# Filler transposes on the tensor engine at the seam between the two phases and in the second turn

A Trainium2 kernel in raw Bass, reviewed for correctness before it was run.

## The reference

~~~python
import numpy as np
import jax
import jax.numpy as jnp
def _softmax(x, axis=-1):
    return jax.nn.softmax(x, axis=axis)
def _gelu(x):
    return jax.nn.gelu(x, approximate=True)
def _silu(x):
    return jax.nn.silu(x)
def _sigmoid(x):
    return jax.nn.sigmoid(x)
def _layernorm(x, axis=-1, eps=1e-05):
    m = jnp.mean(x, axis=axis, keepdims=True)
    v = jnp.var(x, axis=axis, keepdims=True)
    return (x - m) / jnp.sqrt(v + eps)
def _scatter_add(tgt, idx, src, axis=0):
    return tgt.at[idx].add(src)
def _segment_sum(src, seg, n):
    return jax.ops.segment_sum(src, seg, n)
kernel_name = 'mk_gps_d1_gnn_r8_305a37'
def setup_inputs(seed: int=0):
    np.random.seed(seed)
    _w = jnp.asarray
    def _rec_inputs():
        import jax
        import jax.numpy as jnp
        _gk = jax.random.key(seed)
        x = -0.0003713 + 1 * jax.random.normal(jax.random.fold_in(_gk, 1), (12500, 256), jnp.float32)
        src = jax.random.randint(jax.random.fold_in(_gk, 2), (200000,), 0, 12500, jnp.int32)
        dst = jnp.minimum((12500 * jax.random.uniform(jax.random.fold_in(_gk, 3), (200000,)) ** 2.0).astype(jnp.int32), 99999)
        _o = jnp.argsort(dst, stable=True)
        src = src[_o]
        dst = dst[_o]
        return (x, src, dst)
    x, src, dst = _rec_inputs()
    def _L0_gnn_setup():
        import jax, jax.numpy as jnp
        import numpy as np
        N, IN_CH, HEADS, OUT_CH, E = (6250, 256, 4, 64, 100000)
        key = jax.random.key(seed)
        k1, k2, k3, k4, k5 = jax.random.split(key, 5)
        x = jax.random.normal(k1, (N, IN_CH), dtype=jnp.float32)
        edge_index = jax.random.randint(k2, (2, E), 0, N, dtype=jnp.int64)
        bw = float(np.sqrt(6.0 / (IN_CH + HEADS * OUT_CH)))
        ba = float(np.sqrt(6.0 / (HEADS + OUT_CH)))
        weight = jax.random.uniform(k3, (IN_CH, HEADS * OUT_CH), jnp.float32, -bw, bw)
        attn_l = jax.random.uniform(k4, (HEADS, OUT_CH), jnp.float32, -ba, ba)
        attn_r = jax.random.uniform(k5, (HEADS, OUT_CH), jnp.float32, -ba, ba)
        return {'x': x, 'edge_index': edge_index, 'weight': weight, 'attn_l': attn_l, 'attn_r': attn_r}
    _L0_gnn_all = _L0_gnn_setup()
    _L0_gnn_in = {k: v for k, v in _L0_gnn_all.items() if k in ('weight', 'attn_l', 'attn_r')}
    del _L0_gnn_all
    def _L0_mix_setup():
        import jax, jax.numpy as jnp
        import numpy as np
        NHEAD = 8
        ATT_EPS = 1e-06
        LN_EPS = 1e-05
        def _layernorm(x, g, b):
            mu = jnp.mean(x, axis=-1, keepdims=True)
            var = jnp.mean(jnp.square(x - mu), axis=-1, keepdims=True)
            return (x - mu) * jax.lax.rsqrt(var + LN_EPS) * g + b
        key = jax.random.key(seed)
        ks = jax.random.split(key, 7)
        N, L, C = (4, 2048, 256)
        s = 1.0 / np.sqrt(C)
        return {'x': jax.random.normal(ks[0], (N, L, C), jnp.float32), 'Wq': jax.random.normal(ks[1], (C, C), jnp.float32) * s, 'Wk': jax.random.normal(ks[2], (C, C), jnp.float32) * s, 'Wv': jax.random.normal(ks[3], (C, C), jnp.float32) * s, 'Wm': jax.random.normal(ks[4], (C, C), jnp.float32) * s, 'W1': jax.random.normal(ks[5], (2 * C, 2 * C), jnp.float32) * (1.0 / np.sqrt(2 * C)), 'W2': jax.random.normal(ks[6], (2 * C, C), jnp.float32) * (1.0 / np.sqrt(2 * C)), 'g1': jnp.ones((C,), jnp.float32), 'b1': jnp.zeros((C,), jnp.float32), 'g2': jnp.ones((C,), jnp.float32), 'b2': jnp.zeros((C,), jnp.float32)}
    _L0_mix_all = _L0_mix_setup()
    _L0_mix_in = {k: v for k, v in _L0_mix_all.items() if k in ('Wq', 'Wk', 'Wv', 'Wm', 'W1', 'W2', 'g1', 'b1', 'g2', 'b2')}
    del _L0_mix_all
    def _L0_ffn_setup():
        import jax, jax.numpy as jnp
        import numpy as np
        B, A = (512, 8)
        IN, OUT = (256, 256)
        SH1, SH2 = (256, 128)
        EH1, EH2 = (128, 64)
        E, TOPK = (4, 2)
        def _shared_mlp(x, W1, b1, W2, b2, W3, b3):
            h = jax.nn.relu(x @ W1 + b1)
            h = jax.nn.relu(h @ W2 + b2)
            return h @ W3 + b3
        def _experts_mlp(x, eW1, eb1, eW2, eb2, eW3, eb3):
            h = jax.nn.relu(jnp.einsum('baf,efh->ebah', x, eW1) + eb1[:, None, None, :])
            h = jax.nn.relu(jnp.einsum('ebah,ehg->ebag', h, eW2) + eb2[:, None, None, :])
            o = jnp.einsum('ebag,ego->ebao', h, eW3) + eb3[:, None, None, :]
            return jnp.moveaxis(o, 0, -1)
        key = jax.random.key(seed)
        ks = jax.random.split(key, 16)
        s = 0.05
        return {'x': jax.random.normal(ks[0], (B, A, IN), jnp.float32), 'sW1': jax.random.normal(ks[1], (IN, SH1), jnp.float32) * s, 'sb1': jnp.zeros((SH1,), jnp.float32), 'sW2': jax.random.normal(ks[2], (SH1, SH2), jnp.float32) * s, 'sb2': jnp.zeros((SH2,), jnp.float32), 'sW3': jax.random.normal(ks[3], (SH2, OUT), jnp.float32) * s, 'sb3': jnp.zeros((OUT,), jnp.float32), 'eW1': jax.random.normal(ks[4], (E, IN, EH1), jnp.float32) * s, 'eb1': jnp.zeros((E, EH1), jnp.float32), 'eW2': jax.random.normal(ks[5], (E, EH1, EH2), jnp.float32) * s, 'eb2': jnp.zeros((E, EH2), jnp.float32), 'eW3': jax.random.normal(ks[6], (E, EH2, OUT), jnp.float32) * s, 'eb3': jnp.zeros((E, OUT), jnp.float32), 'gW': jax.random.normal(ks[7], (IN, E), jnp.float32) * s, 'gb': jnp.zeros((E,), jnp.float32)}
    _L0_ffn_all = _L0_ffn_setup()
    _L0_ffn_in = {k: v for k, v in _L0_ffn_all.items() if k in ('sW1', 'sb1', 'sW2', 'sb2', 'sW3', 'sb3', 'eW1', 'eb1', 'eW2', 'eb2', 'eW3', 'eb3', 'gW', 'gb')}
    del _L0_ffn_all
    return {'x': x, 'src': src, 'dst': dst, 'L0_gnn_weight': _L0_gnn_in['weight'], 'L0_gnn_attn_l': _L0_gnn_in['attn_l'], 'L0_gnn_attn_r': _L0_gnn_in['attn_r'], 'L0_mix_Wq': _L0_mix_in['Wq'], 'L0_mix_Wk': _L0_mix_in['Wk'], 'L0_mix_Wv': _L0_mix_in['Wv'], 'L0_mix_Wm': _L0_mix_in['Wm'], 'L0_mix_W1': _L0_mix_in['W1'], 'L0_mix_W2': _L0_mix_in['W2'], 'L0_mix_g1': _L0_mix_in['g1'], 'L0_mix_b1': _L0_mix_in['b1'], 'L0_mix_g2': _L0_mix_in['g2'], 'L0_mix_b2': _L0_mix_in['b2'], 'L0_ffn_sW1': _L0_ffn_in['sW1'], 'L0_ffn_sb1': _L0_ffn_in['sb1'], 'L0_ffn_sW2': _L0_ffn_in['sW2'], 'L0_ffn_sb2': _L0_ffn_in['sb2'], 'L0_ffn_sW3': _L0_ffn_in['sW3'], 'L0_ffn_sb3': _L0_ffn_in['sb3'], 'L0_ffn_eW1': _L0_ffn_in['eW1'], 'L0_ffn_eb1': _L0_ffn_in['eb1'], 'L0_ffn_eW2': _L0_ffn_in['eW2'], 'L0_ffn_eb2': _L0_ffn_in['eb2'], 'L0_ffn_eW3': _L0_ffn_in['eW3'], 'L0_ffn_eb3': _L0_ffn_in['eb3'], 'L0_ffn_gW': _L0_ffn_in['gW'], 'L0_ffn_gb': _L0_ffn_in['gb']}
def reference(x, src, dst, L0_gnn_weight, L0_gnn_attn_l, L0_gnn_attn_r, L0_mix_Wq, L0_mix_Wk, L0_mix_Wv, L0_mix_Wm, L0_mix_W1, L0_mix_W2, L0_mix_g1, L0_mix_b1, L0_mix_g2, L0_mix_b2, L0_ffn_sW1, L0_ffn_sb1, L0_ffn_sW2, L0_ffn_sb2, L0_ffn_sW3, L0_ffn_sb3, L0_ffn_eW1, L0_ffn_eb1, L0_ffn_eW2, L0_ffn_eb2, L0_ffn_eW3, L0_ffn_eb3, L0_ffn_gW, L0_ffn_gb):
    import jax
    import jax.numpy as jnp
    def _L0_gnn_ref(x, edge_index, weight, attn_l, attn_r):
        import jax, jax.numpy as jnp
        import numpy as np
        N, IN_CH, HEADS, OUT_CH, E = (6250, 256, 4, 64, 100000)
        heads, out_ch = attn_l.shape
        n = x.shape[0]
        xt = jnp.matmul(x, weight).reshape(-1, heads, out_ch)
        row, col = (edge_index[0], edge_index[1])
        alpha_l = jnp.einsum('ehd,hd->eh', xt[row], attn_l)
        alpha_r = jnp.einsum('ehd,hd->eh', xt[col], attn_r)
        alpha = jax.nn.softmax(jax.nn.leaky_relu(alpha_l + alpha_r, 0.01), axis=1)
        tmp = jnp.einsum('nh,nhd->nd', alpha[:n], xt[col[:n]])
        out = jnp.broadcast_to(tmp[:, None, :], (n, heads, out_ch))
        return out.reshape(n, heads * out_ch)
    def _L0_mix_ref(x, Wq, Wk, Wv, Wm, W1, W2, g1, b1, g2, b2):
        import jax, jax.numpy as jnp
        import numpy as np
        NHEAD = 8
        ATT_EPS = 1e-06
        LN_EPS = 1e-05
        def _layernorm(x, g, b):
            mu = jnp.mean(x, axis=-1, keepdims=True)
            var = jnp.mean(jnp.square(x - mu), axis=-1, keepdims=True)
            return (x - mu) * jax.lax.rsqrt(var + LN_EPS) * g + b
        N, L, C = x.shape
        H = NHEAD
        D = C // H
        q = (x @ Wq).reshape(N, L, H, D)
        k = (x @ Wk).reshape(N, L, H, D)
        v = (x @ Wv).reshape(N, L, H, D)
        Q = jax.nn.elu(q) + 1.0
        K = jax.nn.elu(k) + 1.0
        v = v / L
        KV = jnp.einsum('nshd,nshv->nhdv', K, v)
        Z = 1.0 / (jnp.einsum('nlhd,nhd->nlh', Q, K.sum(axis=1)) + ATT_EPS)
        msg = jnp.einsum('nlhd,nhdv,nlh->nlhv', Q, KV, Z) * L
        msg = msg.reshape(N, L, C) @ Wm
        msg = _layernorm(msg, g1, b1)
        h = jnp.concatenate([x, msg], axis=-1) @ W1
        h = jax.nn.relu(h) @ W2
        msg = _layernorm(h, g2, b2)
        return x + msg
    def _L0_ffn_ref(x, sW1, sb1, sW2, sb2, sW3, sb3, eW1, eb1, eW2, eb2, eW3, eb3, gW, gb):
        import jax, jax.numpy as jnp
        import numpy as np
        B, A = (512, 8)
        IN, OUT = (256, 256)
        SH1, SH2 = (256, 128)
        EH1, EH2 = (128, 64)
        E, TOPK = (4, 2)
        def _shared_mlp(x, W1, b1, W2, b2, W3, b3):
            h = jax.nn.relu(x @ W1 + b1)
            h = jax.nn.relu(h @ W2 + b2)
            return h @ W3 + b3
        def _experts_mlp(x, eW1, eb1, eW2, eb2, eW3, eb3):
            h = jax.nn.relu(jnp.einsum('baf,efh->ebah', x, eW1) + eb1[:, None, None, :])
            h = jax.nn.relu(jnp.einsum('ebah,ehg->ebag', h, eW2) + eb2[:, None, None, :])
            o = jnp.einsum('ebag,ego->ebao', h, eW3) + eb3[:, None, None, :]
            return jnp.moveaxis(o, 0, -1)
        all_out = _experts_mlp(x, eW1, eb1, eW2, eb2, eW3, eb3)
        shared = _shared_mlp(x, sW1, sb1, sW2, sb2, sW3, sb3)
        gates = jax.nn.softmax(x @ gW + gb, axis=-1)
        topv, topi = jax.lax.top_k(gates, TOPK)
        topw = jax.nn.softmax(topv, axis=-1)
        sel = jnp.take_along_axis(all_out, topi[:, :, None, :], axis=-1)
        gated = jnp.sum(sel * topw[:, :, None, :], axis=-1)
        return shared + gated
    edge_index = jnp.stack([src, dst])
    xn = _layernorm(x, axis=-1)
    x = x + _L0_gnn_ref(xn, edge_index, L0_gnn_weight, L0_gnn_attn_l, L0_gnn_attn_r) + _L0_mix_ref(xn[None], L0_mix_Wq, L0_mix_Wk, L0_mix_Wv, L0_mix_Wm, L0_mix_W1, L0_mix_W2, L0_mix_g1, L0_mix_b1, L0_mix_g2, L0_mix_b2)[0]
    x = x + _L0_ffn_ref(_layernorm(x, axis=-1)[None], L0_ffn_sW1, L0_ffn_sb1, L0_ffn_sW2, L0_ffn_sb2, L0_ffn_sW3, L0_ffn_sb3, L0_ffn_eW1, L0_ffn_eb1, L0_ffn_eW2, L0_ffn_eb2, L0_ffn_eW3, L0_ffn_eb3, L0_ffn_gW, L0_ffn_gb)[0]
    return x
_drawn_inputs = setup_inputs
def setup_inputs(seed=0):
    import zlib
    import numpy as np
    out = dict(_drawn_inputs(seed))
    spreads = {'L0_mix_g1': (1.0, 0.2),
     'L0_mix_b1': (0.0, 0.1),
     'L0_mix_g2': (1.0, 0.2),
     'L0_mix_b2': (0.0, 0.1),
     'L0_ffn_sb1': (0.0, 0.8),
     'L0_ffn_sb2': (0.0, 0.445),
     'L0_ffn_sb3': (0.0, 0.1),
     'L0_ffn_eb1': (0.0, 0.8),
     'L0_ffn_eb2': (0.0, 0.8),
     'L0_ffn_eb3': (0.0, 0.286),
     'L0_ffn_gb': (0.0, 0.8)}
    factors = {'L0_ffn_eW1': 3.066, 'L0_ffn_eW2': 2.679}
    for name, (base, spread) in spreads.items():
        noise = np.random.default_rng([zlib.crc32(name.encode()), seed]).standard_normal(out[name].shape)
        drawn = base * np.exp(spread * noise) if base else spread * noise
        out[name] = jnp.asarray(drawn.astype(out[name].dtype))
    for name, factor in factors.items():
        out[name] = (out[name] * factor).astype(out[name].dtype)
    return out
~~~

## The kernel before

This version passed the check below.

Parts that the change does not touch are left out, as marked.

~~~python
import math
from contextlib import ExitStack
import concourse.bass as bass
from concourse import mybir
F32 = mybir.dt.float32
F32R = mybir.dt.float32r
I32 = mybir.dt.int32
ALU = mybir.AluOpType
ACT = mybir.ActivationFunctionType
AXX = mybir.AxisListType.X
N_NODES = 12500
C = 256
HEADS, HEAD_CH = 4, 64
MIX_HEADS, MIX_CH = 8, 32
EXPERTS, TOPK = 4, 2
LN_EPS, ATT_EPS = 1e-5, 1e-6
P = 128
R = 128
T = 4
GR = R * T
NG = -(-N_NODES // GR)
LAST_T = 2
LAST_R = (N_NODES - (NG - 1) * GR) // LAST_T
LAST_AT = (NG - 1) * GR
CK = C // P
BANK = 512
LINE, HALF_LINE = 64, 32
FIRST = 2
WIDE, HELD, KEYS, KEYS_HELD = 2, 3, 1, 2
XT_W = C + HEADS
XA_W = XT_W + HEADS
KX_W = C + 2
XA_PITCH = KX_PITCH = 320
QUAD = 32
PARTS = (0, 8, 16)
# ... lines 36 to 38 left out
W_AT, W_TOTAL = {}, 0
# ... lines 40 to 43 left out
SEMAPHORES = (
    "base", "den", "den_rows", "dx", "e1_mm", "e1_relu", "e2_hi", "e2_lo", "e2_mm", "e2_relu", "e2g",
    "g_hi", "g_mm", "g_split", "gt", "gt_mm", "gw_hi", "gw_mm", "gw_split", "gate_rows", "gates", "gath0", "gath1", "gb", "gnn", "gnn0", "gw", "h_lo", "h_mm", "h_relu", "hb_mm", "ident", "lg", "lg_mm", "lt_mm",
    "idx0", "idx1", "k_exp", "kden", "k_hi", "k_mm", "k_split", "kf", "kvT", "kv_mm", "kx", "kxT", "kxs", "kxt_mm", "mT",
    "mT_hi", "m_mm", "masks", "mt", "mv_x1", "mv_y", "mv_z", "out", "out_mm", "p1_act",
# ... lines 49 to 54 left out
FIRST_LOADS, LATER_LOADS = 3, 27
def gps_layer(nc, A):
    ctx = ExitStack()
    with ctx:
        used = [FIRST]
        def sb(name, shape, dt=F32, stack=ctx, side=None):
            lines = -(-4 * math.prod(shape[1:]) // LINE)
            off = 0 if side is None else (side - used[0]) % 4
            if off:
                stack.enter_context(nc.sbuf_tensor(name + "_side", [P, off * LINE // 4], F32))
                used[0] += off
            made = stack.enter_context(nc.sbuf_tensor(name, shape, dt))
            if -(-4 * math.prod(shape[1:]) // HALF_LINE) % 2:
                stack.enter_context(nc.sbuf_tensor(name + "_fill", [P, HALF_LINE // 4], F32))
            used[0] += lines
            return made
        S = {name: ctx.enter_context(nc.semaphore("s_" + name)) for name in SEMAPHORES}
        def tiles(g):
            return LAST_T if isinstance(g, int) and g == NG - 1 else T
        def nodes(g):
            return LAST_R if isinstance(g, int) and g == NG - 1 else R
        def pair_of(pair, t):
            return (2 * pair, 2 * pair + 1) if t == T else (pair,)
        def xn_done(groups):
            return T * (NG - 1) + LAST_T if isinstance(groups, int) and groups == NG else T * groups
        def due(count):
            return not isinstance(count, int) or count > 0
        table_xt = nc.dram_tensor("table_xt", [N_NODES, XT_W], F32)
        table_al = nc.dram_tensor("table_al", [N_NODES, HEADS], F32)
# ... lines 84 to 89 left out
        xT_hi_rows = nc.dram_tensor("xT_hi_table", [NG, P, CK * GR], F32).ap()
        xT_lo_rows = nc.dram_tensor("xT_lo_table", [NG, P, CK * GR], F32).ap()
        rn_rows = nc.dram_tensor("rn_table", [NG, R, 2 * T], F32).ap()
# ... lines 93 to 95 left out
        src_rows, dst_rows = [
            (A[name][0:LAST_AT].rearrange("(g p j) -> g p j", p=R, j=T),
             A[name][LAST_AT:N_NODES].rearrange("(p j) -> p j", j=LAST_T)) for name in ("src", "dst")]
        ident = sb("ident", [P, P])
        w_hi = sb("w_hi", [P, W_TOTAL], F32R, side=WIDE)
        w_lo = sb("w_lo", [P, W_TOTAL], F32R, side=WIDE)
# ... lines 102 to 128 left out
        LX, LM, LY, LZ = (0, 4), 1, 2, 3
# ... lines 130 to 214 left out
        psum = ctx.enter_context(nc.psum_tensor("psum", [P, 8, BANK], F32))
# ... lines 216 to 223 left out
        def wslice(t, name, chunk, lo=0, n=None):
            at, cols = W_AT[name]
            at += chunk * cols + lo
            return t[:, at:at + (cols if n is None else n)]
        def w1_message(t):
            at = W_AT["W1"][0] + 2 * BANK
            return t[:, at:at + CK * BANK].rearrange("p (c n) -> p c n", c=CK)
        def split_mm(pe, out, w, x, first, last):
            (wh, wl), (xh, xl) = w, x
# ... lines 233 to 245 left out
        def in_two(dma, out, in_, sem, rows=R):
            at = (rows - 1) // 16 * 16
            dma.dma_start(out[0:at], in_[0:at]).then_inc(S[sem], 16)
            dma.dma_start(out[at:rows], in_[at:rows]).then_inc(S[sem], 16)
        def load_idx(sp, v, par):
            n, t = nodes(v), tiles(v)
            for k, of in enumerate((src_rows, dst_rows)):
                sp.dma_start(idx[par][0:n, k, 0:t], group_of(of, v)).then_inc(S[f"idx{par}"], 16)
        def wr(name, chunks):
            at, cols = W_AT[name]
            return w_raw[:, at:at + chunks * cols].rearrange("p (c n) -> p c n", c=chunks)
        def rows_of(name):
            return A[name].rearrange("(c p) n -> p c n", p=P)
# ... lines 259 to 268 left out
        def _(sp):
# ... lines 270 to 295 left out
            def load_weights(v):
# ... lines 297 to 332 left out
                elif v in (15, 16, 17):
                    at = PARTS[v - 15]
                    load(ob_raw[at:at + EXPERTS, :], A["L0_ffn_eb3"])
                    load(ob_raw[at + EXPERTS:at + EXPERTS + 1, :], A["L0_ffn_sb3"].rearrange("(o n) -> o n", o=1))
            def phase1(v, par):
                if not isinstance(v, int) or v + 3 < NG:
                    sp.wait_ge(S["xn1"], xn_done(v + 2))
                    load_x(v + 3, 1 - par, "x")
                elif v + 2 <= NG:
                    sp.wait_ge(S["xn1"], xn_done(v + 2))
                    load_x((v + 3) % 2, (v + 3) % 2, "y")
                    load_idx(sp, (v + 3) % 2, (v + 3) % 2)
                if isinstance(v, int) and v == NG - 3:
                    sp.wait_ge(S["xo0"], 4 * dma16(NG - 3, 0))
                    load_xT(0, 0)
                    load_rn(0, 0)
                if isinstance(v, int) and v == NG - 2:
                    sp.wait_ge(S["xo1"], 4 * dma16(NG - 2, 1))
                    load_rn(1, 1)
# ... lines 352 to 357 left out
            for v in range(NG):
                phase1(v, v % 2)
                load_weights(v)
            sp.wait_ge(S["tab0"], 64 * ((NG + 1) // 2))
# ... lines 362 to 368 left out
            sp.dma_start(gb_bc[:], A["L0_ffn_gb"].partition_broadcast(R)).then_inc(S["gw"], 16)
            def phase2(i, par, a=True, c=True, more=True, next_xT=True):
                if next_xT:
                    sp.wait_ge(S["xT_free"], i)
                    load_xT(i + 1, 1 - par)
                if a and more:
                    sp.wait_ge(S[f"gath{par}"], 8 * dma16(i, par))
                    load_idx(sp, i + 2, par)
                if c:
                    if due(i - 1):
                        sp.wait_ge(S["out"], i - 1)
                    in_two(sp, out_rows[0][i - 2], flat(xmid[par]), f"st{par}")
                if a and more:
                    sp.wait_ge(S["t"], i + 1)
                    load_x(i + 2, par, "y")
                    load_rn(i + 2, par)
            sp.wait_ge(S["gath0"], 8 * dma16(0, 0))
            load_idx(sp, 2, 0)
            sp.wait_ge(S["xT_free"], 1)
            load_xT(2, 0)
            sp.wait_ge(S["gath1"], 8 * dma16(1, 1))
            load_idx(sp, 3, 1)
            for i in range(2):
                sp.wait_ge(S["t"], i + 1)
                load_x(i + 2, i, "y")
                load_rn(i + 2, i)
            steps(sp, phase2, 2, NG - 4)
            for i in range(NG - 4, NG - 2):
                phase2(i, i % 2)
            for i in range(NG - 2, NG + 1):
                phase2(i, i % 2, a=i < NG, more=False, next_xT=i + 1 < NG)
            for pair in range(2):
                cols = slice(pair * C, (pair + 1) * C)
                sp.wait_ge(S["t_out"], pair + 1)
                in_two(sp, out_rows[1][:, cols], flat(xmid[0])[:, cols], "st0", LAST_R)
            sp.wait_ge(S["st0"], 32 * ((NG + 1) // 2) + 32)
            sp.wait_ge(S["st1"], 32 * (NG // 2))
        @block.tensor
        def _(pe):
            def transposes(src, b, done, norm=None, before=0, t=T):
                for j in range(t):
                    if norm is not None:
                        pe.wait_ge(S[norm], before + j + 1)
                    for c in range(CK):
                        last = pe.transpose(psum[:, b + c, j * R:(j + 1) * R], src[:, j, c * P:(c + 1) * P],
                                            ident[0:R, 0:R])
                last.then_inc(S[done], 1)
            def tile(t, c, j):
                return t[:, c, j * R:(j + 1) * R]
            def spread_deviation(i, b, t=T):
                pe.wait_ge(S["rs_m"], i)
                for j in range(t):
                    last = pe.transpose(psum[:, b, j * R:(j + 1) * R], rs[LM][:, j:j + 1].broadcast_to([R, P]),
                                        ident[0:R, 0:R])
                last.then_inc(S["mt"], 1)
            def p1_transpose(v, par):
                if due(v):
                    pe.wait_ge(S["x1T"], v)
                transposes(xn1[par], 0, "x1t", "xn1", T * v, tiles(v))
            def p1_k(v, par):
                pe.wait_ge(S["x1T"], v + 1)
                if due(v):
                    pe.wait_ge(S["kf"], v)
                t = tiles(v)
                for j in range(t):
                    for c in range(CK):
                        last = split_mm(pe, rowt(2, j, t), (tile(x1T_hi[par], c, j), tile(x1T_lo[par], c, j)),
                                        (wk_hi[:, c, :], wk_lo[:, c, :]), c == 0, c == CK - 1)
                last.then_inc(S["k_mm"], 1)
            def p1_table(v, par, pair):
                if due(2 * v + pair):
                    pe.wait_ge(S["xts"], 2 * v + pair)
                for j in pair_of(pair, tiles(v)):
                    for c in range(CK):
                        last = split_mm(pe, psum[0:R, 4 + j % 2, 0:XA_W],
                                        (tile(x1T_hi[par], c, j), tile(x1T_lo[par], c, j)),
                                        (wx_hi[:, c, 0:XA_W], wx_lo[:, c, 0:XA_W]), c == 0, c == CK - 1)
                last.then_inc(S["xt_mm"], 1)
            def p1_kx(v, par, pair, first=False, last=False):
                if pair == 0:
                    pe.wait_ge(S["k_split"], v + 1)
                    pe.wait_ge(S["x_split"], v + 1)
                n, t = nodes(v), tiles(v)
                for j in pair_of(pair, t):
                    for q in range(CK):
                        part = slice(q * P, (q + 1) * P)
                        end = split_mm(pe, psum[:, 6 + q, 0:KX_W], (k_hi[par][0:n, j, part], k_lo[par][0:n, j, part]),
                                       (xr_hi[par][0:n, j, 0:KX_W], xr_lo[par][0:n, j, 0:KX_W]),
                                       first and j == 0, last and j == t - 1)
                if pair == 1:
                    end.then_inc(S["kx"], 1)
            def phase1(v, par, kx=True, more=True):
                p1_k(v, par)
                if more:
                    p1_transpose(v + 1, 1 - par)
                for pair in range(2):
                    p1_table(v, par, pair)
                    if kx:
                        p1_kx(v - 1, 1 - par, pair, first=isinstance(v, int) and v == 1)
            def hidden(name, chunk, o, b, x, n=CK, t=T):
                for c in range(n):
# ... lines 470 to 472 left out
                return last
            def p2_q(i, par, bank=6):
                pe.wait_ge(S[f"xl{par}"], 2 * dma16(i, par))
                for q in range(CK):
                    last = hidden("Wq", 0, q, bank + q, (xT_hi[par], xT_lo[par]), t=tiles(i))
                last.then_inc(S["q_mm"], 1)
            def p2_den(i, bank=6):
                pe.wait_ge(S["q"], i + 1)
                for q in range(CK):
                    for j in range(tiles(i)):
                        last = pe.matmul(psum[j * QUAD:(j + 1) * QUAD, bank, 0:R], kden[:, q, :], tile(qf, q, j),
                                         start=q == 0, stop=q == CK - 1)
                last.then_inc(S["den"], 1)
            def p2_expand(i, bank=6):
                pe.wait_ge(S["den_rows"], i + 1)
                for q in range(CK):
                    pe.matmul(colT(bank + q, t=tiles(i)), den_sel[:, q, :], rdenT[:, 0:tiles(i) * R], start=True,
                              stop=True).then_inc(S["dx"], 1)
            def p2_m(i):
                pe.wait_ge(S["qz"], i + 1)
                t = tiles(i)
                for j in range(t):
                    for q in range(CK):
                        last = split_mm(pe, rowt(6, j, t), (tile(z_hi, q, j), tile(z_lo, q, j)),
                                        (g_hi[:, q, :], g_lo[:, q, :]), q == 0, q == CK - 1)
                    if j % 2 or t < T:
                        last.then_inc(S["m_mm"], 1)
            def w1_part(half, o, b, x, t=T):
                for c in range(CK):
                    k = 2 * half + c
                    last = split_mm(pe, colT(b, t=t),
                                    (wslice(w_hi, "W1", k, o * P, P), wslice(w_lo, "W1", k, o * P, P)),
                                    (x[0][:, c, 0:t * R], x[1][:, c, 0:t * R]), k == 0, k == 3)
                return last
            def first_k(half):
                for j in (2 * half, 2 * half + 1):
                    for c in range(CK):
                        last = split_mm(pe, rowt(2, j), (tile(x1T_hi[0], c, j), tile(x1T_lo[0], c, j)),
                                        (wk_hi[:, c, :], wk_lo[:, c, :]), c == 0, c == CK - 1)
                return last
            pe.wait_ge(S["ident"], 1)
            for half, done in enumerate(("x1t_first", "x1t")):
                for j in range(2):
                    pe.wait_ge(S["xn1"], 2 * half + j + 1)
                    for c in range(CK):
                        last = pe.transpose(psum[:, 4 * half + c, j * R:(j + 1) * R],
                                            xn1[0][:, 2 * half + j, c * P:(c + 1) * P], ident[0:R, 0:R])
                last.then_inc(S[done], 1)
            pe.wait_ge(S["wk_split"], 1)
            pe.wait_ge(S["x1T_first"], 1)
            first_k(0)
            pe.wait_ge(S["x1T"], 1)
            first_k(1).then_inc(S["k_mm"], 1)
            p1_transpose(1, 1)
            pe.wait_ge(S["w_split1"], 1)
            for pair in range(2):
                p1_table(0, 0, pair)
            phase1(1, 1)
            steps(pe, phase1, 2, NG - 2)
            phase1(NG - 2, (NG - 2) % 2)
            phase1(NG - 1, (NG - 1) % 2, more=False)
            pe.wait_ge(S["w_later"], 16 * LATER_LOADS)
            for o in range(4):
                for c in range(CK):
                    last = pe.matmul(psum[:, 0, o:o + 1], wslice(w_raw, "W1", 2 + c, o * P, P), b1_col[:, c:c + 1],
                                     start=c == 0, stop=c == CK - 1)
            last.then_inc(S["hb_mm"], 1)
            pe.wait_ge(S["w_lo"], 1)
            pe.wait_ge(S["kf"], NG)
            p2_q(0, 0, 2)
            for pair in range(2):
                p1_kx(NG - 1, (NG - 1) % 2, pair, last=True)
            pe.wait_ge(S["kxs"], 1)
            pe.wait_ge(S["xts"], 2 * NG)
            for c in range(CK):
                for q in range(CK):
                    last = pe.transpose(psum[:, 4 + c, q * P:(q + 1) * P], kx[:, q, c * P:(c + 1) * P], ident[:])
            last.then_inc(S["kxt_mm"], 1)
            pe.wait_ge(S["kden"], 1)
            p2_den(0)
            pe.wait_ge(S["kxT"], 1)
            for q in range(CK):
                for c in range(CK):
                    last = pe.matmul(psum[:, 1, q * P:(q + 1) * P], wv[:, c, q * P:(q + 1) * P],
                                     kxT[:, c, q * P:(q + 1) * P], start=c == 0, stop=c == CK - 1)
            last.then_inc(S["kv_mm"], 1)
            w1_part(0, 0, 4, (xT_hi[0], xT_lo[0]))
            p2_expand(0)
            pe.wait_ge(S["kvT"], 1)
            for q in range(CK):
                last = pe.matmul(psum[:, 5, q * C:(q + 1) * C], kvT[:, q, :], wm[:, q, :], start=True, stop=True)
            last.then_inc(S["g_mm"], 1)
            for c in range(CK):
                for q in range(CK):
                    last = pe.matmul(psum[:, 0, c * C + q * P:c * C + (q + 1) * P], wm[:, q, c * P:(c + 1) * P],
                                     kvT[:, q, :], start=True, stop=True)
            last.then_inc(S["gt_mm"], 1)
            def w2_pair(i, pair):
                if pair == 0:
                    pe.wait_ge(S["s1_relu"], 2 * (i - 1))
                else:
                    pe.wait_ge(S["e1_relu"], 4 * (i - 1))
                for j in (2 * pair, 2 * pair + 1):
                    for k in range(4):
                        last = split_mm(pe, rowt(0, j), (tile(h_hi, k, j), tile(h_lo, k, j)),
                                        (wslice(w_hi, "W2", k), wslice(w_lo, "W2", k)), k == 0, k == 3)
                last.then_inc(S["w2"], 1)
            def p2_logits(i, t=T, bank=1):
                pe.wait_ge(S["zf"], i - 1)
                for c in range(CK):
                    for j in range(t):
                        last = pe.matmul(psum[j * QUAD:(j + 1) * QUAD, bank, 0:R], gate_w[:, c, :], tile(zf, c, j),
                                         start=c == 0, stop=c == CK - 1)
                last.then_inc(S["lg_mm"], 1)
            def second_experts(i, q, t=T):
                pe.wait_ge(S["e1_relu"], 4 * (i - 2) + 2 * q + 2)
                for m in range(2):
                    e = 2 * q + m
                    last = pe.matmul(psum[m * HEAD_CH:(m + 1) * HEAD_CH, 2 + q, 0:t * R], second_w[:, e, :],
                                     e1[:, e, 0:t * R], start=True, stop=True)
                last.then_inc(S["e2_mm"], 1)
            def phase2(i, par, second=False):
                xT, mT, zT = (xT_hi[par], xT_lo[par]), (mT_hi, mT_lo), (z_hi, z_lo)
                xT_old = (xT_hi[1 - par], xT_lo[1 - par])
                if not second:
                    pe.wait_ge(S["y"], i - 1)
                spread_deviation(i, MT2_BANK if second else 0)
                w1_part(0, 2, 6, xT_old)
                w1_part(0, 3, 7, xT_old).then_inc(S["xT_free"], 1)
                if second:
                    pe.wait_ge(S["qm"], i)
                else:
                    pe.wait_ge(S["out"], i - 2)
                p2_q(i, par, Q_BANK)
                pe.wait_ge(S["mT"], i)
                ahead = 3 if second else 2
                for o in range(ahead):
                    w1_part(1, o, 4 + o, mT).then_inc(S["h_mm"], 1)
                transposes(row_z, 0, "zt", "z_norm", T * (i - 2))
                for o in range(ahead, 4):
                    w1_part(1, o, 4 + o, mT).then_inc(S["h_mm"], 1)
                if second:
                    p2_den(i, Q_BANK)
                pe.wait_ge(S["zT"], i - 1)
                pe.wait_ge(S["h_relu"], 4 * (i - 1) + 2)
                hidden("sW1", 0, 0, 5, zT).then_inc(S["s1_mm"], 1)
                p2_logits(i)
                if not second:
                    p2_den(i, Q_BANK)
                hidden("sW1", 0, 1, 0, zT).then_inc(S["s1_mm"], 1)
                pe.wait_ge(S["h_relu"], 4 * (i - 1) + 4)
                for e in range(EXPERTS):
                    if e == 1:
                        pe.wait_ge(S["s1_relu"], 2 * (i - 2) + 1)
                        pe.wait_ge(S["lg"], i - 1)
                        pe.transpose(psum[0:R, 5, 0:P], logitsT[:], ident[:]).then_inc(S["lt_mm"], 1)
                    hidden("eW1", 2 * e, 0, E1_BANKS[e], zT).then_inc(S["e1_mm"], 1)
                pe.wait_ge(S["h_lo"], 2 * i)
                for pair in range(2):
                    w2_pair(i, pair)
                pe.wait_ge(S["gate_rows"], i - 1)
                pe.transpose(psum[:, 5, 0:R], flat(scale_rows), ident[0:R, 0:R]).then_inc(S["scale_t"], 1)
                p2_expand(i)
                pe.wait_ge(S["s1_lo"], i - 1)
                hidden("sW2", 0, 0, 4, (s1_hi, s1_lo)).then_inc(S["s2_mm"], 1)
                for q in range(2):
                    second_experts(i, q)
                pe.wait_ge(S["scaleT"], i - 1)
                pe.wait_ge(S["s2_out"], i - 1)
                for q in range(2):
                    last = pe.matmul(colT(4 + q), gate_sel[:, q, :], scaleT[:], start=True, stop=True)
                last.then_inc(S["gb"], 1)
                p2_m(i)
                pe.wait_ge(S["e2g"], 2 * (i - 1))
                w1_part(0, 0, 4, xT, tiles(i))
                w1_part(0, 1, 5, xT, tiles(i))
                pe.wait_ge(S["s2_lo"], i - 1)
                pe.wait_ge(S["e2_relu"], 2 * (i - 1))
                for j in range(T):
                    out = rowt(2, j)
                    pe.matmul(out, scaleT[:, j * R:(j + 1) * R], out_bias[:], start=True, stop=False)
                    split_mm(pe, out, (s2_hi[:, j * R:(j + 1) * R], s2_lo[:, j * R:(j + 1) * R]),
                             (wslice(w_hi, "sW3", 0), wslice(w_lo, "sW3", 0)), False, False)
                    if j == 0:
                        pe.wait_ge(S["e2_lo"], i - 1)
                    for q in range(2):
                        last = split_mm(pe, out, (tile(h_hi, q, j), tile(h_lo, q, j)),
                                        (wslice(w_hi, "eW3", q), wslice(w_lo, "eW3", q)), False, q == 1)
                last.then_inc(S["out_mm"], 1)
            def expert(e, bank, t=T):
                hidden("eW1", 2 * e, 0, bank, (z_hi, z_lo), t=t).then_inc(S["e1_mm"], 1)
            def logits_and_s1(i, t=T):
                pe.wait_ge(S["zT"], i - 1)
                hidden("sW1", 0, 0, 5, (z_hi, z_lo), t=t).then_inc(S["s1_mm"], 1)
                p2_logits(i, t)
                hidden("sW1", 0, 1, 0, (z_hi, z_lo), t=t).then_inc(S["s1_mm"], 1)
            def turn_logits(i):
                pe.wait_ge(S["lg"], i - 1)
                pe.wait_ge(S["s1_relu"], 2 * (i - 2) + 1)
                pe.transpose(psum[0:R, 5, 0:P], logitsT[:], ident[:]).then_inc(S["lt_mm"], 1)
            def turn_gates(i):
                pe.wait_ge(S["gate_rows"], i - 1)
                pe.transpose(psum[:, 5, 0:R], flat(scale_rows), ident[0:R, 0:R]).then_inc(S["scale_t"], 1)
            def second_shared(bank, t=T):
                hidden("sW2", 0, 0, bank, (s1_hi, s1_lo), t=t).then_inc(S["s2_mm"], 1)
            def spread_gates(i, t=T):
                pe.wait_ge(S["scaleT"], i - 1)
# ... lines 680 to 739 left out
            def end_turn():
                i, t = NG + 1, LAST_T
                pe.wait_ge(S["lg"], i - 1)
                pe.transpose(psum[0:R, END_LOGITS, END_LOGITS_AT:END_LOGITS_AT + P], logitsT[:],
                             ident[:]).then_inc(S["lt_mm"], 1)
                pe.wait_ge(S["zT"], i - 1)
                for o in range(2):
# ... lines 747 to 805 left out
            turn1()
            phase2(2, 0, second=True)
            steps(pe, phase2, 3, NG - 1)
            phase2(NG - 1, (NG - 1) % 2)
# ... lines 810 to 812 left out
        def _(act):
# ... lines 814 to 824 left out
            def p1_copyT(v, par):
# ... lines 826 to 831 left out
                act.activation(x1T_hi[par][:, :, 0:t * R], colT(0, 2, t), ACT.Copy).then_inc(S["x1T_hi"], 1)
            def phase1(v, par, more=2):
                act.wait_ge(S["k_mm"], v + 1)
                if due(v - 1):
                    act.wait_ge(S["k_split"], v - 1)
                t = tiles(v)
                act.activation(kf[par][:, 0:t, :], rows4(2, t), ACT.Exp).then_inc(S["k_exp"], 1)
                if more >= 1:
                    p1_copyT(v + 1, 1 - par)
                for pair in range(2):
# ... lines 842 to 848 left out
                    act.activation(xts[par][:, to, :], psum[0:R, of, 0:XT_W], ACT.Copy).then_inc(S["xts"], 1)
                if more >= 2:
                    p1_norm(v + 2, par)
            p1_norm(0, 0)
# ... lines 853 to 856 left out
            p1_norm(1, 1)
            phase1(0, 0)
            phase1(1, 1)
            steps(act, phase1, 2, NG - 3)
            act.wait_ge(S["w_later"], 16 * LATER_LOADS)
            for v in range(NG - 3, NG):
                phase1(v, v % 2, more=NG - 1 - v)
                if v == NG - 2:
                    act.wait_ge(S["w2_mean"], 1)
# ... lines 866 to 890 left out
            def copy_scales(i, t=T):
# ... lines 892 to 895 left out
                last.then_inc(S["scaleT"], 1)
            def expert(i, e, bank, t=T):
                act.wait_ge(S["e1_mm"], 4 * (i - 2) + e + 1)
                act.activation(e1[:, e, 0:t * R], colT(bank, t=t), ACT.Relu,
                               bias=e1_bias[:, e:e + 1]).then_inc(S["e1_relu"], 1)
            def soft_exp(i, a, c):
# ... lines 902 to 904 left out
            def first_head(v, par):
# ... lines 906 to 911 left out
                last.then_inc(S["gnn0"], 1)
            def phase2(i, par, second=False):
                if not second:
                    first_head(i - 1, 1 - par)
                act.wait_ge(S["qm"], i)
# ... lines 917 to 925 left out
                def z_high():
                    act.wait_ge(S["zt"], i - 1)
                    act.activation(z_hi[:], colT(0, 2), ACT.Copy).then_inc(S["z_hi"], 1)
                if second:
                    act.wait_ge(S["h_lo"], 1)
                    first_relu(0)
# ... lines 932 to 979 left out
            def top_exp(i):
                act.wait_ge(S["gates"], i - 1)
                act.activation(top_e[:], soft_e[:, 0, :, :], ACT.Exp).then_inc(S["top_exp"], 1)
            def second_shared(i, bank=S2_BANK, t=T):
                act.wait_ge(S["s2_mm"], i - 1)
                n = t * R
                act.activation(relu[2][:, 0, 0:n], colT(bank, t=t), ACT.Relu,
                               bias=s2_bias[:, 0:1]).then_inc(S["s2_out"], 1)
                act.drain()
# ... lines 989 to 1087 left out
            turn1()
            phase2(2, 0, second=True)
            steps(act, phase2, 3, NG - 1)
            phase2(NG - 1, (NG - 1) % 2)
# ... lines 1092 to 1094 left out
        def _(dve):
# ... lines 1096 to 1112 left out
            def p1_lowT(v, par):
# ... lines 1114 to 1116 left out
                tt(x1T_lo[par][:, :, now], colT(0, 2, t), x1T_hi[par][:, :, now], ALU.subtract).then_inc(S["x1T"], 1)
            def phase1(v, par, more=2):
                if due(v - 1):
                    dve.wait_ge(S["kx"], v - 1)
                t = tiles(v)
                dve.wait_ge(S["xn1"], xn_done(v + 1))
                if isinstance(v, int) and v < 2:
                    dve.wait_ge(S["xr_ones"], 1)
                dve.tensor_copy(xr_hi[par][:, 0:t, 0:C], xn1[par][:, 0:t, :]).then_inc(S["xr_hi"], 1)
                if more >= 2:
                    p1_stats(v + 2, par)
                dve.wait_ge(S["k_exp"], v + 1)
# ... lines 1129 to 1131 left out
                stt(k, rows4(2, t), 1.0, k, ALU.add, ALU.max).then_inc(S["kf"], 1)
                if more >= 1:
                    p1_lowT(v + 1, 1 - par)
                dve.drain()
# ... lines 1136 to 1161 left out
            tt(wx_lo[:, :, 0:XA_W], wx_raw[:], wx_hi[:, :, 0:XA_W], ALU.subtract).then_inc(S["w_split1"], 1)
            phase1(0, 0)
            phase1(1, 1)
            steps(dve, phase1, 2, NG - 3)
            w2 = w_raw[:, W_AT["W2"][0]:W_AT["W2"][0] + 4 * C].rearrange("p (k n) -> p k n", k=4)
            per = MIX_HEADS // CK
            def small_constants():
# ... lines 1169 to 1173 left out
                for e in range(EXPERTS):
                    hi, lo = PARTS[0] + e, PARTS[1] + e
                    tt(gate_sel[:, e // 2, e % 2 * HEAD_CH:(e % 2 + 1) * HEAD_CH],
                       ident[:, hi:hi + 1].broadcast_to([P, HEAD_CH]),
                       ident[:, lo:lo + 1].broadcast_to([P, HEAD_CH]), ALU.add)
                dve.reduce_sum(low_rows[:, 0:QUAD], ident[:].rearrange("p (j r) -> p r j", r=QUAD), AXX)
                dve.reduce_sum(third[:], ident[:, PARTS[2]:PARTS[2] + 8], AXX)
# ... lines 1181 to 1201 left out
            def second_parts(n):
# ... lines 1203 to 1205 left out
                if n == 1:
                    for k in range(4):
                        stt(wslice(w_lo, "W2", k), wslice(w_raw, "W2", k), w2_nmean[:, k:k + 1],
                            wslice(w_hi, "W2", k), ALU.add, ALU.subtract)
            def feature_low(i, bank=6):
                dve.wait_ge(S["q_mm"], i + 1)
                t = tiles(i)
                ts(qf[:, :, 0:t * R], colT(bank, 2, t), 0.0, None, ALU.min).then_inc(S["q_min"], 1)
            def feature_high(i, bank=6):
                dve.wait_ge(S["q_exp"], i + 1)
                t = tiles(i)
                now = qf[:, :, 0:t * R]
                stt(now, colT(bank, 2, t), 0.0, now, ALU.max, ALU.add).then_inc(S["q"], 1)
            for v in range(NG - 3, NG):
                phase1(v, v % 2, more=NG - 1 - v)
# ... lines 1221 to 1237 left out
            dve.tensor_copy(h_bias[:], psum[:, 0, 0:4])
            def soft_chain_in(i, par, a, c, bank=5, at=0):
                if a:
                    dve.wait_ge(S[f"gath{par}"], 8 * dma16(i, par))
# ... lines 1242 to 1280 left out
            def top_weights(i):
# ... lines 1282 to 1298 left out
                at = PARTS[1]
                tt(scale_rows[:, :, at:at + EXPERTS], top_e[:], top_hi[:], ALU.subtract).then_inc(S["gate_rows"], 1)
            def one_over_den(i, bank=6):
                dve.wait_ge(S["den"], i + 1)
                t = tiles(i)
# ... lines 1304 to 1351 left out
            def message_low(i, t=T):
                now = slice(0, t * R)
                dve.wait_ge(S["mT_hi"], i)
                tt(mT_lo[:, :, now], qm[:, :, now], mT_hi[:, :, now], ALU.subtract).then_inc(S["mT"], 1)
            def phase2(i, par, a=True, b=True, c=True, more=True, second=False):
                if b and second:
                    residual(i - 1, 1 - par, (0,))
# ... lines 1359 to 1508 left out
            def end_turn():
# ... lines 1510 to 1532 left out
                for j in range(t):
                    at = xmid[par][:, j, :]
                    dve.wait_ge(S["out_mm"], i - 2 + j + 1)
                    tt(at, at, psum[0:R, END_OUT[j], 0:C], ALU.add).then_inc(S["t_out"], 1)
            def over_den(i, bank):
                for q in range(CK):
                    dve.wait_ge(S["dx"], 2 * i + q + 1)
                    tt(qm[:, q, :], qf[:, q, :], colT(bank + q), ALU.mult).then_inc(S["q_den"], 1)
            def query_low(i):
                for q in range(CK):
# ... lines 1543 to 1606 left out
        def _(pool):
# ... lines 1608 to 1630 left out
            pool.affine_select(out=ident[:], in_=ident[:], compare_op=ALU.not_equal, fill=1.0, base=0,
                               pattern=[[-1, P]], channel_multiplier=1).then_inc(S["ident"], 1)
            rstd(LX[0], "mv_x1", 1, "rs_x1", plus_one=rn1[0][:, 0, :])
            pool.memset(gate_w[:], 0.0)
# ... lines 1635 to 1641 left out
            def p1_rstd(v, par):
# ... lines 1643 to 1646 left out
                rstd(LX[par], "mv_x1", v + 1, "rs_x1", plus_one=rn1[par][:, 0, :])
            def phase1(v, par, more=True):
                pool.wait_ge(S["xr_hi"], v + 1)
                if due(v - 1):
# ... lines 1651 to 1678 left out
            def low(out, src, hi, done):
                ptt(out, src, hi, ALU.subtract).then_inc(S[done], 1)
            def phase2(i, par, a=True, b=True, c=True, more=True):
                ahead = a and more and b
                if a:
# ... lines 1684 to 1742 left out
_INS = ["x", "src", "dst", "L0_gnn_weight", "L0_gnn_attn_l", "L0_gnn_attn_r", "L0_mix_Wq", "L0_mix_Wk", "L0_mix_Wv",
# ... lines 1744 to 1746 left out
def kernel(**inputs):
# ... lines 1748 to 1752 left out
    for name in _INS:
        a = np.ascontiguousarray(inputs[name])
        arrays[f"in_{name}"] = a
        aps[name] = nc.dram_tensor(f"in_{name}", a.shape, mybir.dt.from_np(a.dtype), kind="ExternalInput").ap()
    aps["out"] = nc.dram_tensor("out_0", (N_NODES, C), F32, kind="ExternalOutput").ap()
# ... lines 1758 to 1761 left out
~~~

## The change

The tensor engine idles at the end of phase 1, through the key/value product chain, and in the second turn of phase 2, so its clock drops back to the cold rate. A helper, `keep_clock`, issues transposes of the identity matrix into PSUM space that holds nothing needed, so that the array stays busy while other engines catch up. The last phase-1 trip is written out so that fillers can sit between its table and key products. No result reads what the fillers write.

~~~diff
--- before.py
+++ after.py
@@ -412,8 +412,11 @@
                     for c in range(CK):
                         last = pe.transpose(psum[:, b + c, j * R:(j + 1) * R], src[:, j, c * P:(c + 1) * P],
                                             ident[0:R, 0:R])
                 last.then_inc(S[done], 1)
+            def keep_clock(n, bank, at=0):
+                for _ in range(n):
+                    pe.transpose(psum[:, bank, at:at + P], ident[:], ident[:])
             def tile(t, c, j):
                 return t[:, c, j * R:(j + 1) * R]
             def spread_deviation(i, b, t=T):
                 pe.wait_ge(S["rs_m"], i)
@@ -529,9 +532,14 @@
                 p1_table(0, 0, pair)
             phase1(1, 1)
             steps(pe, phase1, 2, NG - 2)
             phase1(NG - 2, (NG - 2) % 2)
-            phase1(NG - 1, (NG - 1) % 2, more=False)
+            p1_k(NG - 1, (NG - 1) % 2)
+            for pair in range(2):
+                p1_table(NG - 1, (NG - 1) % 2, pair)
+                if pair == 0:
+                    keep_clock(9, 1)
+                p1_kx(NG - 2, NG % 2, pair)
             pe.wait_ge(S["w_later"], 16 * LATER_LOADS)
             for o in range(4):
                 for c in range(CK):
                     last = pe.matmul(psum[:, 0, o:o + 1], wslice(w_raw, "W1", 2 + c, o * P, P), b1_col[:, c:c + 1],
@@ -541,14 +549,16 @@
             pe.wait_ge(S["kf"], NG)
             p2_q(0, 0, 2)
             for pair in range(2):
                 p1_kx(NG - 1, (NG - 1) % 2, pair, last=True)
+            keep_clock(14, 1)
             pe.wait_ge(S["kxs"], 1)
             pe.wait_ge(S["xts"], 2 * NG)
             for c in range(CK):
                 for q in range(CK):
                     last = pe.transpose(psum[:, 4 + c, q * P:(q + 1) * P], kx[:, q, c * P:(c + 1) * P], ident[:])
             last.then_inc(S["kxt_mm"], 1)
+            keep_clock(7, 1)
             pe.wait_ge(S["kden"], 1)
             p2_den(0)
             pe.wait_ge(S["kxT"], 1)
             for q in range(CK):
@@ -556,8 +566,9 @@
                     last = pe.matmul(psum[:, 1, q * P:(q + 1) * P], wv[:, c, q * P:(q + 1) * P],
                                      kxT[:, c, q * P:(q + 1) * P], start=c == 0, stop=c == CK - 1)
             last.then_inc(S["kv_mm"], 1)
             w1_part(0, 0, 4, (xT_hi[0], xT_lo[0]))
+            keep_clock(6, 5)
             p2_expand(0)
             pe.wait_ge(S["kvT"], 1)
             for q in range(CK):
                 last = pe.matmul(psum[:, 5, q * C:(q + 1) * C], kvT[:, q, :], wm[:, q, :], start=True, stop=True)
@@ -626,10 +637,14 @@
                         pe.wait_ge(S["s1_relu"], 2 * (i - 2) + 1)
                         pe.wait_ge(S["lg"], i - 1)
                         pe.transpose(psum[0:R, 5, 0:P], logitsT[:], ident[:]).then_inc(S["lt_mm"], 1)
                     hidden("eW1", 2 * e, 0, E1_BANKS[e], zT).then_inc(S["e1_mm"], 1)
+                if second:
+                    keep_clock(9, 5, 2 * P)
                 pe.wait_ge(S["h_lo"], 2 * i)
                 for pair in range(2):
+                    if second and pair == 1:
+                        keep_clock(24, 5, 2 * P)
                     w2_pair(i, pair)
                 pe.wait_ge(S["gate_rows"], i - 1)
                 pe.transpose(psum[:, 5, 0:R], flat(scale_rows), ident[0:R, 0:R]).then_inc(S["scale_t"], 1)
                 p2_expand(i)
~~~

## The check

The check is the build for the chip, then a run in the instruction-level simulator with its race detector on. The run must end, and the outputs must be finite and agree with the reference within bounds. The ways it can end:

A. it passes
B. a data race: two accesses to the same memory (SBUF, PSUM or DRAM) that nothing orders, a PSUM bank conflict among them
C. a semaphore race: a wait that different increments can meet, or an increment or clear that is not ordered with a wait and can change what the wait sees
D. deadlock or hang: instructions wait on each other for ever, whether the build finds the cycle, the simulator stops, or the run times out
E. NaN or inf turns up in an output or on the way
F. wrong values: finite, but they differ from the reference by more than the check allows
G. a read of memory that was never written or still holds another tile's data, or an access out of bounds
H. the build refuses the kernel: no space, an operand or instruction that the hardware rules do not allow, or a check of the builder such as low-precision accumulation
I. the chip stops the program with an error

## The review, before the run

**The written-out trip.** `phase1(NG - 1, (NG - 1) % 2, more=False)` becomes `p1_k`, two `p1_table` calls and `p1_kx(NG - 2, NG % 2, pair)`. With NG = 25, `1 - par` is 1 and `NG % 2` is 1. `first` was false there already. Waits and increments are unchanged.

**Semaphores and operands.** `keep_clock` has no wait and no increment, so no count moves and no deadlock can arise. It reads only `ident`, which PE awaited at its start through `pe.wait_ge(S["ident"], 1)`. Input, identity and output are [128, 128] fp32, and columns 256:384 fit in the bank.

**`keep_clock(9, 1)`.** Bank 1 last held transposes of `xn1`. `p1_k` for v = 24 waits `x1T` ≥ 25. The DVE subtract that raises it reads banks 0 and 1 and uses ACT's `x1T_hi`, so both readers are done. No later `p1_transpose` is issued. Safe.

**`keep_clock(14, 1)` and `keep_clock(7, 1)`.** `hb_mm` uses bank 0, `p2_q(0, 0, 2)` banks 2 and 3, `p1_kx` banks 6 and 7, the `kx` transposes 4 and 5, and `p2_den(0)` bank 6. Bank 1 is next written by the `kv_mm` group, later in PE order, with `start=c == 0`. Safe.

**`keep_clock(6, 5)`.** Bank 5 held half of the transposed `kx`. PE has passed `pe.wait_ge(S["kxT"], 1)`, and the kv products need both chunks, so the bank has been read. The open `w1_part(0, 0, 4, ...)` group is in bank 4, so a filler's start flag cannot clear its bits. `g_mm` rewrites bank 5 later on PE. Safe.

**The two fillers in `phase2(2, 0, second=True)`: `keep_clock(9, 5, 2 * P)` and `keep_clock(24, 5, 2 * P)`.** These deserve the least trust. In expert trip e = 1, PE issues `pe.transpose(psum[0:R, 5, 0:P], logitsT[:], ident[:])` and raises `lt_mm`. DVE's `soft_chain_in(..., bank=5, at=0)` then takes the logits out of bank 5.

Before the change, the next PE write to bank 5 was the `scale_rows` transpose, behind `pe.wait_ge(S["gate_rows"], i - 1)`. DVE raises that at the end of the gate chain, so the read was ordered first.

Now nine transposes write bank 5 straight after experts 1 to 3. PE has no wait between the `lt_mm` increment and them. The waits on `s1_relu`, `lg` and `h_relu` all precede the logits transpose, so they say nothing about DVE's later read. The further 24 come after `h_lo` and `s1_relu`, neither of which visibly shows that the logits were read.

Columns 256:384 do not overlap 0:128, so logits keep their values and no accumulation is open. Disjoint columns are not enough, however. The Trainium skill's PSUM page says a TensorE write and a VectorE read in one bank and 32-partition quadrant collide even at different columns, and asks for ordering by bank and quadrant. Both accesses here cover all four quadrants.

The rest of the kernel respects banks. The first group's half transposes use `4 * half + c` although separate columns were available, and `p2_m` raises `m_mm` per bank.

The doubt is the detector's grain. If it compares only bytes, or needs overlap in simulated time and DVE reads during experts 1 to 3, the version passes. `END_LOGITS_AT` hints that the end turn may share a bank by columns.

**Numerics.** Fillers reach no output, and the later transpose into bank 5 overwrites its own columns.

Chances: A 36%, B 57%, C 1%, D 1%, E 1%, F 2%, G 1%, H 1%, I 0%.

Forecast: B

## The result

The version failed with a data race.

~~~text
PsumBankConflict: PSUM bank conflict (core 0): DVE READ(psum) and the earlier PE WRITE(psum) both use PSUM bank 5, partitions 0-31, and nothing orders them: the earlier instruction is PE instruction #2348 and engine DVE is only synchronized with PE instructions through #2321. Two engines may not access one 2048-byte PSUM bank within the same 32-partition quadrant at the same time, reads included and whether or not their bytes overlap (here partitions 0-127 on PE and 0-127 on DVE): the bank is one single-ported RAM per partition and the hardware does not arbitrate. On trn2 the NEFF runs to completion and NRT reports TRAINIUM_NC_ERROR_TYPE_PSUM_COLLISION (NRT_EXEC_COMPLETED_WITH_ERR, code 1004), a colliding read can return corrupted data and a colliding Activation or DVE write is mostly dropped; measured for every pairing of a PE write, an Activation read or write and a DVE read or write in one block, clean across quadrants and across banks. Order the two with a semaphore wait, or put them on different banks. (neuron-cc's scheduler fences such pairs, in a pass concourse does not run; Tile serializes the accesses to each PSUM bank.)
Prior Instruction I-1697 :  PE Matmult out=[dt.float32@psum_set+2816:[[4096, 128], [1, 128]]] in=[dt.float32@ident_set:[[128, 128], [1, 128]], dt.float32@ident_set:[[128, 128], [1, 128]]] start_tensor_calc=True stop_tensor_calc=True is_transpose=True tile_size=(128, 128) tile_position=(0, 0) 
Current Instruction I-4658 : DVE TensorTensor wait:S[s_lt_mm]>=1 out=[dt.float32@soft_set:[[32, 128], [1, 16]]] in=[dt.float32@psum_set+2560:[[4096, 128], [32, 4], [1, 4]], dt.float32@gb_bc_set:[[4, 128], [0, 4], [1, 4]]] op=AluOpType.add 
~~~

## The repair

A later version passed the same check. Against the failing version:

~~~diff
--- before.py
+++ after.py
@@ -508,31 +508,36 @@
                                     (x[0][:, c, 0:t * R], x[1][:, c, 0:t * R]), k == 0, k == 3)
                 return last
             def first_k(half):
                 for j in (2 * half, 2 * half + 1):
                     for c in range(CK):
                         last = split_mm(pe, rowt(2, j), (tile(x1T_hi[0], c, j), tile(x1T_lo[0], c, j)),
                                         (wk_hi[:, c, :], wk_lo[:, c, :]), c == 0, c == CK - 1)
                 return last
             pe.wait_ge(S["ident"], 1)
+            keep_clock(30, 6)
             for half, done in enumerate(("x1t_first", "x1t")):
                 for j in range(2):
                     pe.wait_ge(S["xn1"], 2 * half + j + 1)
                     for c in range(CK):
                         last = pe.transpose(psum[:, 4 * half + c, j * R:(j + 1) * R],
                                             xn1[0][:, 2 * half + j, c * P:(c + 1) * P], ident[0:R, 0:R])
                 last.then_inc(S[done], 1)
+                if half == 0:
+                    keep_clock(8, 6)
+            keep_clock(8, 6)
             pe.wait_ge(S["wk_split"], 1)
             pe.wait_ge(S["x1T_first"], 1)
             first_k(0)
             pe.wait_ge(S["x1T"], 1)
             first_k(1).then_inc(S["k_mm"], 1)
             p1_transpose(1, 1)
+            keep_clock(8, 6)
             pe.wait_ge(S["w_split1"], 1)
             for pair in range(2):
                 p1_table(0, 0, pair)
             phase1(1, 1)
             steps(pe, phase1, 2, NG - 2)
             phase1(NG - 2, (NG - 2) % 2)
             p1_k(NG - 1, (NG - 1) % 2)
             for pair in range(2):
                 p1_table(NG - 1, (NG - 1) % 2, pair)
@@ -633,23 +638,23 @@
                 hidden("sW1", 0, 1, 0, zT).then_inc(S["s1_mm"], 1)
                 pe.wait_ge(S["h_relu"], 4 * (i - 1) + 4)
                 for e in range(EXPERTS):
                     if e == 1:
                         pe.wait_ge(S["s1_relu"], 2 * (i - 2) + 1)
                         pe.wait_ge(S["lg"], i - 1)
                         pe.transpose(psum[0:R, 5, 0:P], logitsT[:], ident[:]).then_inc(S["lt_mm"], 1)
                     hidden("eW1", 2 * e, 0, E1_BANKS[e], zT).then_inc(S["e1_mm"], 1)
                 if second:
-                    keep_clock(9, 5, 2 * P)
+                    keep_clock(9, 3)
                 pe.wait_ge(S["h_lo"], 2 * i)
                 for pair in range(2):
                     if second and pair == 1:
-                        keep_clock(24, 5, 2 * P)
+                        keep_clock(24, 3)
                     w2_pair(i, pair)
                 pe.wait_ge(S["gate_rows"], i - 1)
                 pe.transpose(psum[:, 5, 0:R], flat(scale_rows), ident[0:R, 0:R]).then_inc(S["scale_t"], 1)
                 p2_expand(i)
                 pe.wait_ge(S["s1_lo"], i - 1)
                 hidden("sW2", 0, 0, 4, (s1_hi, s1_lo)).then_inc(S["s2_mm"], 1)
                 for q in range(2):
                     second_experts(i, q)
                 pe.wait_ge(S["scaleT"], i - 1)
~~~

## Which parts matter

Each of these was run through the same check:

- the repair without its part at lines 517 to 517 (from `for half, done in enumerate(("x1t_first", "x1t")):`) of the failing version: passed the check
- the repair without its part at lines 524 to 524 (from `pe.wait_ge(S["wk_split"], 1)`) of the failing version: passed the check
- the repair without its part at lines 530 to 530 (from `pe.wait_ge(S["w_split1"], 1)`) of the failing version: passed the check
- only the part of the repair at lines 642 to 642 (from `keep_clock(9, 5, 2 * P)`) of the failing version: failed with a data race ("PsumBankConflict: PSUM bank conflict (core 0): PE WRITE(psum) and the earlier DVE READ(psum) both use PSUM bank 5, partitions 0-31, and nothing orders them: the earlier instruction is DVE instruction #495 and engine PE is only synchronized with DVE instructions through #484. Two engines may not access one 2048-byte PSUM bank within the same 32-partition quadrant at the same time, reads included and whether or not their bytes overlap (here partitions 0-127 on DVE and 0-127 on PE): the bank is one single-ported RAM per partition and the hardware does not a")
- the repair without its part at lines 646 to 646 (from `keep_clock(24, 5, 2 * P)`) of the failing version: failed with a data race ("PsumBankConflict: PSUM bank conflict (core 0): PE WRITE(psum) and the earlier DVE READ(psum) both use PSUM bank 5, partitions 0-31, and nothing orders them: the earlier instruction is DVE instruction #495 and engine PE is only synchronized with DVE instructions through #484. Two engines may not access one 2048-byte PSUM bank within the same 32-partition quadrant at the same time, reads included and whether or not their bytes overlap (here partitions 0-127 on DVE and 0-127 on PE): the bank is one single-ported RAM per partition and the hardware does not a")
- only the part of the repair at lines 517 to 517 (from `for half, done in enumerate(("x1t_first", "x1t")):`) of the failing version: failed with a data race, as before

## Why

**Where it happens.** The fault lies in the two fillers of `phase2(2, 0, second=True)`: `keep_clock(9, 5, 2 * P)` and `keep_clock(24, 5, 2 * P)`. The tool names the prior write at `psum_set+2816`. With banks of 512 floats, 2816 = 5 * 512 + 256, which is bank 5, column 256. The other filler in bank 5, `keep_clock(6, 5)`, starts at column 0, which is 2560. So the writer is one of these two calls.

The reader is the DVE add of the logits and `gb_bc`, at `psum_set+2560`, which is bank 5, column 0. The one wait that the message prints on it is `S[s_lt_mm]>=1`.

**Order of events.**
1. In expert trip e = 1, PE transposes the logits into `psum[0:R, 5, 0:P]` and raises `lt_mm`.
2. PE goes on with experts 1, 2 and 3 and then the nine fillers. No wait is printed between that increment and the fillers.
3. DVE passes its wait on `lt_mm` and reads bank 5. Nothing orders this read with the fillers.

The instruction numbers fit. DVE is synchronized through #2321 and the write is #2348, 27 later. Nine fillers leave 18, which is three experts times two chunks times three products per `split_mm`. On that count #2321 is the logits transpose and #2348 the ninth filler. The bodies of `hidden` and `split_mm` are left out, so the three products are inferred.

Before the change, the next PE write to bank 5 was the `scale_rows` transpose, behind `pe.wait_ge(S["gate_rows"], i - 1)`. DVE raises `gate_rows` at the end of the gate chain, after its read. The fillers come before that wait.

**The repair.** It moves both calls to bank 3: `keep_clock(9, 3)` and `keep_clock(24, 3)`. This is a cure: the fillers no longer share a bank with the logits read, so that pair needs no semaphore. The next writer of bank 3 visible in `phase2` is `second_experts`, also on PE. What used bank 3 earlier, and what `E1_BANKS` holds, is left out. The passing run is the evidence that bank 3 is free there.

The runs show that moving only the nine is not enough. With the 24 still in bank 5, the check fails the other way round: a PE write after DVE read #495, with PE synchronized with DVE only through #484. So the waits on `h_lo` and `s1_relu` do not cover read #495. Moving only the 24 was not run. The first message, together with the count above, indicates that the nine conflict on their own.

The `keep_clock(30, 6)` and `keep_clock(8, 6)` lines near the start of the PE program have nothing to do with the fault. Leaving out any of those three parts still passes, and the first of them alone fails as before.

**Not settled.** The message does not say whether the two accesses overlapped in simulated time. The partial runs do not print which DVE instruction is #495.

## On a chip

Yes, whenever the two accesses overlap in time: the Trainium skill's PSUM page reports that a TensorE write and a VectorE read in one bank and quadrant raise `PSUM_COLLISION`, and that the reader mostly gets wrong data, at disjoint columns too. Here the read carries the gate logits, so routing could go wrong. Nothing shown says how often the two would overlap on a chip in this kernel.

## The review in hindsight

The review forecast B and named the right place. The deciding step was to list PE's waits between the `lt_mm` increment and the nine fillers and find none: "PE has no wait between the `lt_mm` increment and them." It then judged the pair by bank and quadrant instead of by column. Its doubt about the 24 was also borne out: with only the nine moved, the run still fails.

Its clause "Columns 256:384 do not overlap 0:128, so logits keep their values" holds for stored bytes, and the review rightly adds at once that disjoint columns are not enough: on a chip the value that DVE reads during a collision is not safe.

Part of the doubt behind the 36% for A was "If it compares only bytes". Option B of the check already lists a PSUM bank conflict among the data races, and the tool's message states that it objects "whether or not their bytes overlap". The `END_LOGITS_AT` hint was weak evidence, since the ordering in the end turn lies in lines left out.

## What to carry to other kernels

When dummy PE work is added to keep the array busy, treat each dummy write as a real write to its whole PSUM bank, even in columns that nobody reads. For each one, list the ScalarE and VectorE reads and writes of that bank still outstanding, and find the PE wait that proves they are done. A semaphore that PE raised for a reader shows that the reader may start, not that it has finished. If no such wait stands before the filler, look for another bank and check that one in the same way: accesses of other engines still outstanding, later accesses that nothing orders after the filler, values still needed, and accumulation groups still open there, whose bits a filler's start flag would clear.
